# A change to a kernel

A Trainium2 kernel in raw Bass. Each change is traced through the code before it is run; then its result is given, and at the end why.

## The inputs

From the reference program:

~~~python
kernel_name = 'mk_seq_preln_d1_jaxref_r8_167e5a'
~~~

The reference program's inputs, by name, type and shape:

~~~text
L0_attn_x: float32 [2, 1024, 128]
L0_attn_Wq: float32 [128, 128]
L0_attn_bq: float32 [128]
L0_attn_Wk: float32 [128, 128]
L0_attn_bk: float32 [128]
L0_attn_Wv: float32 [128, 128]
L0_attn_bv: float32 [128]
L0_attn_Wo: float32 [128, 128]
L0_attn_bo: float32 [128]
L0_attn_rel_emb: float32 [32, 16]
L0_ffn_router_w: float32 [8, 128]
L0_ffn_router_b: float32 [8]
L0_ffn_w1: float32 [8, 128, 512]
L0_ffn_b1: float32 [8, 512]
L0_ffn_w2: float32 [8, 512, 128]
L0_ffn_b2: float32 [8, 128]
L0_ffn_gamma: float32 [128]
L0_ffn_beta: float32 [128]
~~~

## The kernel

This version passes the check below. Parts that the changes do not touch are left out, as marked.

~~~python
from contextlib import ExitStack
import numpy as np
import concourse.bass as bass
from concourse import mybir
F32 = mybir.dt.float32
BF16 = mybir.dt.bfloat16
FP16 = mybir.dt.float16
ALU = mybir.AluOpType
ACT = mybir.ActivationFunctionType
AX = mybir.AxisListType
B, N, D, H, HD = 2, 1024, 128, 16, 8
F = 512
NBUCKET, MAXDIST = 32, 128
SCALE = float(HD) ** -0.5
EPS = 1e-5
TILES = B * N // 128
TPB = N // 128
HG = 4
GPB = H // HG
G = B * GPB
NPART = 3
HP = HG // 2
KS = (NPART * 2 + 1) * HD
MROW = KS
KST = MROW + 2
IC = 512
NEG = -1.0e30
BSC = 64.0
LSC = 2048.0
MASK16 = -60000.0
BW = 384
NEARU = 240
XC = BW // 128
STEPS = [(ic, jb) for ic in range(N // IC) for jb in range(4 * (ic + 1))]
NSTEP = len(STEPS)
FIRST_STEP = {ic: STEPS.index((ic, 0)) for ic in range(N // IC)}
def step_cols(ic, jb):
    off = max(0, jb * 128 - ic * IC)
    return off, IC - off
def s_units():
    out = []
    for ib in range(TPB):
# ... lines 43 to 49 left out
                        out.append(("far", ib, [2 * q + e for q in range(q0, q0 + nh)], j0, pw, piece))
        for e in range(2):
            out.append(("near", ib, [2 * q + e for q in range(HP)]))
        if ib == 3:
            split0 = len(out) - 1
    out.insert(split0 + 5, ("m", 0))
    out.append(("m", 1))
    return out, split0
UNITS, SPLIT0 = s_units()
NU = len(UNITS)
NSM = 3
JOBS = list(range(NU))
SPLIT = {SPLIT0: 0, NU - 2: 1}
assert NU % NSM == 0
NEAR0, NEAR1 = 176, 240
def near_cols(ic, jb):
    i0 = ic * IC + step_cols(ic, jb)[0]
    out = []
    for c, n in enumerate((NEAR0, NEAR1)):
        end = min(jb * 128 + n, (ic + 1) * IC)
        if end > i0:
            out.append((c, i0 - jb * 128 + 64 - 64 * c, end - i0))
    return out
def order_of(g):
    ks = list(range(NU - 1))
    if g == 0:
        ks.remove(M0)
        ks.insert(M0_FIRST, M0)
    return ks
def stream():
    out = []
    for g in range(G):
        for k in order_of(g):
            if g and k == M1_BEFORE:
                out.append((g - 1, NU - 1))
            out.append((g, k))
    return out + [(G - 1, NU - 1)]
M1_BEFORE = 2
M0 = UNITS.index(("m", 0))
M0_FIRST = SPLIT0 + 3
STREAM = stream()
POS = {gk: n for n, gk in enumerate(STREAM)}
def side(k):
    return UNITS[k][2][0] % 2
UNITS_AT = {
    (0, 1): [(0, (40,)), (1, (0,)), (1, (1,))], (1, 0): [(0, (41,)), (1, (2, 3))], (1, 4): [(1, (4,))],
    (2, 0): [(1, (5,))], (2, 1): [(1, (6,))], (2, 4): [(1, (7, 8))], (3, 4): [(1, (9, 10))], (4, 0): [(1, (11,))],
    (4, 4): [(1, (12, 13))], (5, 0): [(1, (14, 15)), (1, (16,))], (5, 4): [(1, (17,)), (1, (18, 19))],
    (6, 0): [(1, (20,))], (6, 4): [(1, (21, 22))], (7, 0): [(1, (23, 24))], (7, 4): [(1, (25, 26))],
    (8, 0): [(1, (27, 28))], (8, 4): [(1, (29, 30))], (9, 0): [(1, (31, 32))], (9, 4): [(1, (33,))],
    (10, 0): [(1, (34, 35))], (11, 0): [(1, (36, 37))], (11, 3): [(1, (38,))], (11, 6): [(1, (39,))],
}
BATCH1_AT = {0: ("T", 0), 2: ("Q", 0), 3: ("K", 0), 5: ("V", 0), 7: ("T", 1), 9: ("Q", 1), 10: ("K", 1), 12: ("V", 1)}
RECIP_AFTER = (6, 14, 22, 30)
OWN0 = 23
UNITS_AT0 = {
    (-1, 1): [(0, (23, 24))], (-1, 3): [(0, (25,))], (0, 0): [(0, (26, 27)), (0, (28, 29))],
    (0, 2): [(0, (30,)), (0, (31,))], (0, 4): [(0, (32, 33))], (1, 0): [(0, (34, 35)), (0, (36, 37))],
    (1, 2): [(0, (38,))], (1, 3): [(0, (39,))], (2, 0): [(0, (40,))], (2, 1): [(1, (0, 1)), (0, (41,))],
    (2, 3): [(1, (2,)), (1, (3,))], (2, 4): [(1, (4, 5))], (3, 0): [(1, (6,)), (1, (7, 8))], (3, 3): [(1, (9,))],
    (3, 4): [(1, (10, 11))], (4, 2): [(1, (12,))], (5, 0): [(1, (13, 14))], (5, 1): [(1, (15,))],
    (5, 2): [(1, (16,))], (6, 0): [(1, (17, 18))], (6, 4): [(1, (19, 20))], (7, 0): [(1, (21, 22))],
    (7, 4): [(1, (23, 24))], (8, 0): [(1, (25, 26))], (8, 4): [(1, (27, 28))], (9, 0): [(1, (29, 30))],
    (9, 2): [(1, (31,))], (9, 4): [(1, (32, 33))], (10, 3): [(1, (34, 35))], (11, 1): [(1, (36, 37))],
    (11, 4): [(1, (38, 39))],
}
def by_scalar(g, k):
    return g > 0 and UNITS[k][0] == "m"
def reduced(n):
    return sum(not by_scalar(*gk) for gk in STREAM[:max(n + 1, 0)])
def maxima_at(table):
    out = {}
    for (s, gap), jobs in table.items():
        for own, ks in jobs:
            if UNITS[ks[0]][0] == "m":
                out.setdefault((s, gap >= 2), []).append((own, UNITS[ks[0]][1]))
    return out
ON_PE = 2
WITHIN = [("y", 0), ("t", 0), ("h0", 0), ("y", 1), ("h1", 0), ("t", 1), ("h2", 0), ("h3", 0),
          ("h0", 1), ("h1", 1)]
WITHIN_AT = {1: 0, 4: 1, 5: 2, 6: 4, 8: 5, 9: 6, 10: 8, 11: 9}
AFTER = ([("y", 2), ("o", 0), ("h2", 1), ("h3", 1), ("t", 2), ("o", 1), ("y", 3)] + [(f"h{f}", 2) for f in range(4)]
         + [("p", 2), ("t", 3), ("o", 2)] + [(f"h{f}", 3) for f in range(4)] + [("p", 3), ("o", 3)])
TASKS2 = WITHIN + AFTER
def after_banks():
    out, n = [], 0
    for kind, c in AFTER:
        if (kind, c) == ("o", 2):
            out.append(out[AFTER.index(("p", c))])
        else:
            out.append(n % 8)
            n += 1
    return out
BANKS2 = [4 + i % 2 for i in range(len(WITHIN))] + after_banks()
def tasks_at(s):
    if s not in WITHIN_AT:
        return range(0)
    later = [v for k, v in WITHIN_AT.items() if k > s]
    return range(WITHIN_AT[s], min(later) if later else len(WITHIN))
def last_on_bank(n):
    return next((m for m in range(n - 1, -1, -1) if BANKS2[m] == BANKS2[n]), None)
def wait_apart(eng, semaphore, value):
    if not isinstance(value, int):
        value = eng.to_reg(value)
        eng.wait_ge(semaphore, 1)
    eng.wait_ge(semaphore, value)
def build(nc, x, early, late, vectors, table, out):
    ctx = ExitStack()
    with ctx:
        def sb(name, shape, dt=F32):
            return ctx.enter_context(nc.sbuf_tensor(name, shape, dt))
        def sem(name):
            return ctx.enter_context(nc.semaphore(name))
        X = sb("X", [128, TILES, D])
        XN = sb("XN", [128, TILES, D])
        xnT = sb("xnT", [128, B, N])
        QS = sb("QS", [128, B, 2, NPART, N], BF16)
        QA = sb("QA", [128, 2, 2, HP, IC], BF16)
        KA = sb("KA", [128, 2, 2, HP, IC], BF16)
        TT = sb("TT", [128, GPB, HG, NEARU], FP16)
        NBH = sb("NBH", [128, H, 256], BF16)
        VG = sb("VG", [128, TPB, G, HG, 2 * HD])
        PT = sb("PT", [128, 3, HG, IC])
        OT = sb("OT", [128, G, N])
        FM = sb("FM", [128, TPB, HG, 3])
        NM = sb("NM", [128, 2, 16])
        MC = sb("MC", [128, 2, 4, 2, 2, HP], BF16)
        mrow = sb("mrow", [8, 2, IC], BF16)
        junk = sb("junk", [128, NSM, HG, 256], BF16)
        eps = sb("eps", [128, 1])
        idle = sb("idle", [128, IC], BF16)
        idb = sb("idb", [128, 128], BF16)
        flb = sb("flb", [128, 64 + 128], BF16)
        warm = sb("warm", [128, 1])
        tmp4 = sb("tmp4", [128, TILES])
        early_s = sb("early_s", [128, 5 * D + 64 + 8 + 2 * XC])
        wq_s, wk_s, wv_s, idf = (early_s[:, i * D:(i + 1) * D] for i in range(4))
        flp = early_s[:, 4 * D:5 * D + 64]
        cols = early_s[:, 5 * D + 64:5 * D + 72]
        mk_s = early_s[:, 5 * D + 72:5 * D + 72 + 2 * XC].rearrange("p (a c o) -> p a c o", a=2, o=1)
        late_s = sb("late_s", [128, D + 2 * F])
        wo_s, w1_s = late_s[:, 0:D], late_s[:, D:D + F]
        w2_s = late_s[:, D + F:D + 2 * F].rearrange("p (t d) -> p t d", d=D)
        rows = sb("rows", [128, 5, D])
        table_s = sb("table_s", [NBUCKET, H + 2 * BW])
        emb_s = table_s[:, 0:H]
        oh_s = table_s[:, H:H + 2 * BW].rearrange("p (a x) -> p a x", a=2)
        Ff = sb("Ff", [128, XC, H])
        F16 = sb("F16", [128, 2, XC, H], FP16)
        Fr = sb("Fr", [128, XC, H], BF16)
        st6 = sb("st6", [128, TILES, 6])
        mv = sb("mv", [128, TILES, 2])
        sd = sb("sd", [128, TILES])
        rs = sb("rs", [128, TILES])
        U = sb("U", [128, 2, IC])
        Z = sb("Z", [128, 2, IC])
        mhalf = sb("mhalf", [128, 8])
        work = QS[:, :, :, :, :].rearrange("p b q a n -> p (b q a n)").bitcast(F32)
        X1 = work[:, 4 * IC:8 * IC].rearrange("p (t d) -> p t d", d=D)
        T2 = [work[:, 8 * IC:9 * IC], work[:, 9 * IC:10 * IC]] + [
            OT[:, 0:1, c * IC:(c + 1) * IC].rearrange("p o n -> p (o n)") for c in range(2)]
# ... lines 211 to 213 left out
        def hidden(c, f):
            if c % 2 == 0:
                return hid[0][:, f * IC:(f + 1) * IC]
            return hid[1 + f // 2][:, (f % 2) * IC:(f % 2 + 1) * IC]
        R = [PT[:, 1, :, :], OT[:, 4:6, :].rearrange("p g (c n) -> p (g c) n", n=IC)]
        TL = OT[:, 6:8, :].rearrange("p g n -> p (g n)").bitcast(FP16)[:, 0:NEARU * H]
        rev = PT[:, 0, :, :].rearrange("p h n -> p (h n)").bitcast(BF16)
        NUM, DEN = XN, xnT
        ps = ctx.enter_context(nc.psum_tensor("ps", [128, 8, 512], F32))
        ST = ps[:, 0:4, :].rearrange("p (b h) n -> p b h n", b=2)
        SM = ps[:, 4:4 + NSM, :]
        OV = ps[:, 7, :]
        qk_d = nc.dram_tensor("qk_scratch", (2, 2, 2 * G, NPART * HD, HP * IC), BF16, kind="Internal")
        f16_d = nc.dram_tensor("f16_scratch", (2, BW, H), FP16, kind="Internal")
        fr_d = nc.dram_tensor("fr_scratch", (BW, H), BF16, kind="Internal")
# ... lines 229 to 303 left out
        LOADED_Q, LOADED_K = 16 * 6, 16 * 4
        STORED_Q, STORED_K = 16 * HP, 16 * NPART
        LINE = HP * IC
        TILE = NPART * HD * LINE
        SIDE = 2 * G * TILE
        def load_q(eng, g, p, c):
            at = 2 * c * SIDE + 2 * g * TILE
            for e in range(2):
                for u in range(2):
                    r0 = 64 * e + 24 * u
                    eng.dma_start(QA[r0:r0 + 24, p, c, :, :].rearrange("r h n -> r (h n)"),
                                  bass.AP(qk_d, at + e * TILE, [[LINE, NPART * HD], [1, LINE]])
                                  ).then_inc(s_ldqk[p][c], 16)
            for e in range(2):
                eng.dma_start(QA[64 * e + 48:64 * e + KS, p, c, :, :].rearrange("r h n -> r (h n)"),
                              bass.AP(qk_d, at + e * TILE, [[NPART * LINE, HD], [1, LINE]])
                              ).then_inc(s_ldqk[p][c], 16)
        def load_k(eng, g, p, c, done=s_ldqk):
            at = (2 * c + 1) * SIDE + 2 * g * TILE
            for e in range(2):
                eng.dma_start(KA[64 * e:64 * e + 48, p, c, :, :].rearrange("r h n -> r (h n)"),
                              bass.AP(qk_d, at + e * TILE, [[LINE, 2 * HD], [0, NPART], [1, LINE]])
                              ).then_inc(done[p][c], 16)
            for e in range(2):
                eng.dma_start(KA[64 * e + 48:64 * e + KS, p, c, :, :].rearrange("r h n -> r (h n)"),
                              bass.AP(qk_d, at + e * TILE + 2 * HD * LINE, [[LINE, HD], [1, LINE]])
                              ).then_inc(done[p][c], 16)
        def store_rows(eng, b, c, hp, g0, g1, done):
            at = 2 * c * SIDE + b * 2 * GPB * TILE + 2 * g0 * TILE + hp * IC
            eng.dma_start(bass.AP(qk_d, at, [[NPART * LINE, 16 * (g1 - g0)], [LINE, NPART], [1, IC]]),
                          QS[64 * hp + 16 * g0:64 * hp + 16 * g1, b, 0, :, c * IC:(c + 1) * IC]).then_inc(done, 16)
        def store_keys(eng, b, c, a, g0, g1, done):
            at = (2 * c + 1) * SIDE + b * 2 * GPB * TILE + 2 * g0 * TILE + a * HD * LINE
            eng.dma_start(bass.AP(qk_d, at, [[TILE, 2 * (g1 - g0)], [IC, HD * HP], [1, IC]]),
                          QS[32 * g0:32 * g1, b, 1, a, c * IC:(c + 1) * IC]).then_inc(done, 16)
        def move_row(eng, e, p, half, done):
            r0 = 64 * e + MROW
            eng.dma_start(QA[r0:r0 + 2, p, half, :, :], mrow[4 * e:4 * e + 4, half, :]).then_inc(done, 16)
        def gather_den(eng, g, c0, c1, done):
            b, hg = g // GPB, g % GPB
            for h in range(HG):
                r0 = 32 * hg + HD * h
                eng.dma_start(DEN[r0:r0 + HD, b, c0:c1], OT[32 * h + HD:32 * h + 2 * HD, g, c0:c1]).then_inc(done, 16)
        def gather_num(eng, g, c0, c1, done):
            b, hg = g // GPB, g % GPB
            num = NUM[:, b * TPB:(b + 1) * TPB, :].rearrange("p t d -> p (t d)")
            for h in range(HG):
                r0 = 32 * hg + HD * h
                eng.dma_start(num[r0:r0 + HD, c0:c1], OT[32 * h:32 * h + HD, g, c0:c1]).then_inc(done, 16)
        def left_bank(eng, n):
            if n >= 0 and by_scalar(*STREAM[n]):
                g, k = STREAM[n]
                eng.wait_ge(s_mrow[UNITS[k][1]], g)
            else:
                eng.wait_ge(s_smf, NSM + reduced(n))
        def row_of(half):
            return NU - 1 if half else M0
        @block.sync
        def _(sp):
# ... lines 363 to 366 left out
            def store(b, c, qk, g0=0):
                if (b, c, qk) != (0, 0, 0):
                    sp.wait_ge(s_q3[b][qk], c + 1 if b or qk else c)
                for i in range(HP if qk == 0 else NPART):
                    (store_rows if qk == 0 else store_keys)(sp, b, c, i, g0, GPB, s_qst[b][c][qk])
            def move_m(p, half, g):
                left_bank(sp, POS[g, row_of(half)])
                for e in range(2 if g else 1):
                    move_row(sp, e, p, half, s_md[half])
            def gather(g, c0, c1, done):
                gather_den(sp, g, c0, c1, done)
                gather_num(sp, g, c0, c1, done)
# ... lines 379 to 416 left out
            def gather_all(g):
                sp.wait_ge(s_ov, 2 + 2 * (g + 1))
                gather(g, 0, N, s_g[g // GPB])
            def load(g, p, sums=()):
                if g:
                    second_half(g + 1, 1 - p)
                move_m(p, 1, g)
                for k in sums[:1]:
                    gather_all(k)
                move_m(1 - p, 0, g + 1)
                sp.wait_ge(s_str, 2 * NSTEP * g + 2 * (FIRST_STEP[1] + 4))
                if g + 2 == GPB:
                    for c in range(2):
                        sp.wait_ge(s_qst[1][c][0], STORED_Q)
                load_q(sp, g + 2, p, 0)
                for k in sums[1:]:
                    gather_all(k)
            def second_half(g, p):
                sp.wait_ge(s_str, 2 * NSTEP * (g - 1))
                load_q(sp, g, p, 1)
            for r in range(0, G // 2 - 2):
                for p in range(2):
                    load(2 * r + p, p)
            load(G - 4, 0, sums=(0, 1))
            load(G - 3, 1, sums=(2, 3))
            second_half(G - 1, 1)
            move_m(0, 1, G - 2)
# ... lines 444 to 464 left out
        def _(pool):
            def ones(p):
                nc.gpsimd.memset(KA[:, p, :, :, :].rearrange("p c h n -> p (c h n)"), 1.0).then_inc(s_zero, 1)
            def add_bv(b):
                for half in range(2):
                    pool.wait_ge(s_vc, 2 * b + half + 1)
                    v = VG[:, 4 * half:4 * half + 4, b * GPB:(b + 1) * GPB, :, 0:HD].rearrange("p t g h d -> p t (g h) d")
                    bv = rows[:, 0, :].rearrange("p (o x d) -> p o x d", o=1, d=HD)
                    nc.gpsimd.tensor_tensor(v, v, bv.broadcast_to([128, 4, H, HD]), ALU.add).then_inc(s_v, 1)
            def second_batch_norm(k):
                for t in range(4 * k, 4 * k + 4):
                    last = nc.gpsimd.tensor_scalar(XN[:, t, :], X[:, t, :], mv[:, t, 0:1], rs[:, t:t + 1],
                                                   ALU.subtract, ALU.mult)
                last.then_inc(s_xn, 1)
# ... lines 479 to 485 left out
            q = QS[:, 0, 0, :, 0:IC]
            nc.gpsimd.tensor_tensor(q[:, 2, :], R[0][:, 0, :], q[:, 1, :], ALU.subtract).then_inc(s_lo, 1)
            pool.wait_ge(s_zero, 3)
            pool.wait_ge(s_p2, 1)
            pool.wait_ge(s_first[1], 16 * NPART)
            load_k(pool, 0, 0, 0, s_ldk)
            pool.wait_ge(s_rs, 1)
            second_batch_norm(2)
            pool.wait_ge(s_ff, 1)
            nc.gpsimd.tensor_copy(F16[:, 0, :, :], Ff[:, :, :]).then_inc(s_p3, 1)
            pool.wait_ge(s_p3, 1)
            nc.gpsimd.tensor_tensor(Ff[:, :, :], Ff[:, :, :], F16[:, 0, :, :], ALU.subtract).then_inc(s_p3, 1)
            pool.wait_ge(s_p3, 2)
            nc.gpsimd.tensor_scalar(F16[:, 1, :, :], Ff[:, :, :], LSC, None, ALU.mult).then_inc(s_f, 1)
            second_batch_norm(3)
            pool.wait_ge(s_qst[0][1][1], STORED_K)
            load_k(pool, 0, 0, 1, s_ldk)
            pool.wait_ge(s_rows, 16)
            add_bv(0)
            for k in range(4):
                c, qk = k // 2, k % 2
                q = QS[:, 1, qk, :, c * IC:(c + 1) * IC]
                pool.wait_ge(s_r, k + 1)
                nc.gpsimd.tensor_copy(q[:, 0, :], R[1][:, k, :]).then_inc(s_p0, 1)
                pool.wait_ge(s_p0, 3 * k + 1)
                nc.gpsimd.tensor_tensor(R[1][:, k, :], R[1][:, k, :], q[:, 0, :], ALU.subtract).then_inc(s_p0, 1)
                pool.wait_ge(s_p0, 3 * k + 2)
                nc.gpsimd.tensor_copy(q[:, 1, :], R[1][:, k, :]).then_inc(s_p0, 1)
                pool.wait_ge(s_p0, 3 * k + 3)
                nc.gpsimd.tensor_tensor(q[:, 2, :], R[1][:, k, :], q[:, 1, :], ALU.subtract).then_inc(s_q3[1][qk], 1)
                if k == 0:
                    pool.wait_ge(s_qst[0][0][1], STORED_K)
                    load_k(pool, 1, 1, 0, s_ldk)
                    load_k(pool, 1, 1, 1, s_ldk)
            add_bv(1)
            pool.wait_ge(s_xn, 4)
            for t in range(TILES):
                nc.gpsimd.tensor_tensor(X[:, t, :], X[:, t, :], rows[:, 1, :], ALU.add).then_inc(s_xb, 1)
            def split_maxima(g, half):
                v = 2 * (g - 1) + half
                nm3 = NM[:, half, :].rearrange("p (i q e) -> p i e q", q=HP, e=2)
                m0, m1 = (MC[:, half, :, :, q, :] for q in range(2))
                pool.wait_ge(s_nm, v + 1)
                nc.gpsimd.tensor_copy(m0, nm3).then_inc(s_mc, 1)
                pool.wait_ge(s_mc, v + 1)
                nc.gpsimd.tensor_tensor(m1, nm3, m0, ALU.subtract).then_inc(s_ms, 1)
            for g in range(G - 1):
                p = g % 2
                if g:
                    pool.wait_ge(s_str, 2 * NSTEP * g)
                    load_k(pool, g + 1, 1 - p, 1, s_ldk)
                    split_maxima(g, 1)
                split_maxima(g + 1, 0)
                if g + 2 == GPB:
                    for c in range(2):
                        pool.wait_ge(s_qst[1][c][1], STORED_K)
                if g + 2 < G:
                    pool.wait_ge(s_str, 2 * NSTEP * g + 2 * (FIRST_STEP[1] + 4))
                    load_k(pool, g + 2, p, 0, s_ldk)
            split_maxima(G - 1, 1)
            np2 = [1]
            def own(ins):
                np2[0] += 1
                ins.then_inc(s_p2, 1)
                pool.wait_ge(s_p2, np2[0])
            def rstd(c, dst, ready, done, n):
                pool.wait_ge(ready, n)
                v = tmp4[:, 4 * c:4 * c + 4]
                own(nc.gpsimd.tensor_scalar(v, mv[:, 4 * c:4 * c + 4, 1], EPS, None, ALU.add))
                nc.gpsimd.tensor_tensor(dst[:, 4 * c:4 * c + 4], v, mhalf[:, 0:4], ALU.pow).then_inc(done, 1)
            def add_rows(c):
                pool.wait_ge(e_pe["t"], c + 1)
                if c < ON_PE:
                    t = T2[c].rearrange("p (t d) -> p t d", d=D)
                    nc.gpsimd.tensor_tensor(t, t, rows[:, 4:5, :].broadcast_to([128, 4, D]), ALU.add).then_inc(e_tb, 1)
                x1 = X1[:, 4 * c:4 * c + 4, :]
                nc.gpsimd.tensor_tensor(x1, x1, rows[:, 3:4, :].broadcast_to([128, 4, D]), ALU.add).then_inc(e_xb, 1)
            own(nc.gpsimd.memset(tmp4[:, :], 0.0))
            rstd(0, sd, e_v2, e_r2, 1)
            rstd(1, sd, e_v2, e_r2, 2)
            add_rows(0)
            add_rows(1)
            rstd(2, sd, e_v2, e_r2, 3)
            add_rows(2)
            rstd(0, rs, e_v3, e_r3, 1)
            rstd(3, sd, e_v2, e_r2, 4)
            rstd(1, rs, e_v3, e_r3, 2)
            rstd(2, rs, e_v3, e_r3, 3)
        @block.scalar
        def _(act):
            act.dma_start(table_s[:, :], table).then_inc(s_tab, 16)
            act.dma_start(early_s[:, :], early).then_inc(s_early, 16)
            act.wait_ge(s_eps, 1)
            nc.scalar.activation(warm[:, :], eps[:, :], ACT.Sqrt).then_inc(s_warm, 1)
            def turned(b, half):
                act.wait_ge(s_tp, TASK["T", b, half] + 1)
                nc.scalar.copy(xnT[:, b, half * IC:(half + 1) * IC], ps[:, BANK["T", b, half], :]).then_inc(s_xt, 1)
            def first_parts(c):
                for qk in range(2):
                    act.wait_ge(s_tp, TASK["QK"[qk], 0, c] + 1)
                    nc.scalar.activation(QS[:, 0, qk, 0, c * IC:(c + 1) * IC], ps[:, BANK["QK"[qk], 0, c], :],
                                         ACT.Identity, bias=cols[:, qk:qk + 1]).then_inc(s_q1, 1)
            def whole(c):
                for qk in range(2):
                    act.wait_ge(s_tp, TASK["QK"[qk], 1, c] + 1)
                    nc.scalar.activation(R[1][:, 2 * c + qk, :], ps[:, BANK["QK"[qk], 1, c], :],
                                         ACT.Identity, bias=cols[:, qk:qk + 1]).then_inc(s_r, 1)
            def copy_v(b, half):
                act.wait_ge(s_tp, TASK["V", b, half] + 1)
                nc.scalar.copy(VG[:, 4 * half:4 * half + 4, b * GPB:(b + 1) * GPB, :, 0:HD].rearrange("p t g h d -> p t (g h) d"),
                               ps[:, BANK["V", b, half], :].rearrange("p (t x d) -> p t x d", t=4, d=HD)
                               ).then_inc(s_vc, 1)
            def copy_nbh(i):
                act.wait_ge(s_flip, i + 1)
                nc.scalar.copy(NBH[:, :, 32 * i:32 * i + 32],
                               ps[:, FLIP_BANK[i], :].rearrange("p (c h) -> p h c", h=H)).then_inc(s_nbh, 1)
            def deviation(k, n=1):
                act.wait_ge(s_var, k + n)
                nc.scalar.activation(sd[:, 4 * k:4 * (k + n)], mv[:, 4 * k:4 * (k + n), 1], ACT.Sqrt,
                                     bias=eps[:, :]).then_inc(s_sd, 1)
            def copy_tt(hg):
                nc.scalar.copy(TT[:, hg, :, :], TL.rearrange("p (u h) -> p h u", h=H)[:, HG * hg:HG * hg + HG, :]).then_inc(s_tt, 1)
            deviation(0)
            turned(0, 0)
            deviation(1)
            act.wait_ge(s_early, 16)
            first_parts(0)
            act.wait_ge(s_mid, 2)
            store_keys(act, 0, 0, 1, 0, 1, s_first[1])
            act.wait_ge(s_q3[0][1], 1)
            store_keys(act, 0, 0, 2, 0, 1, s_first[1])
            copy_nbh(0)
            turned(0, 1)
            deviation(2, 2)
            copy_nbh(2)
            first_parts(1)
            for i in NBH_ACT[2:]:
                copy_nbh(i)
            for half in range(2):
                copy_v(0, half)
            turned(1, 0)
            act.wait_ge(s_warm, 1)
            nc.scalar.activation(warm[:, :], eps[:, :], ACT.Exp).then_inc(s_warm, 1)
            whole(0)
            copy_v(1, 0)
            turned(1, 1)
            whole(1)
            copy_v(1, 1)
            act.wait_ge(s_tl, 32)
            copy_tt(0)
            left_bank(act, POS[0, M0])
            move_row(act, 1, 0, 0, s_mda[0])
            def exps(g, s):
                off, w = step_cols(*STEPS[s])
                for q in range(2):
                    act.wait_ge(s_str, 2 * NSTEP * g + 2 * s + q + 1)
                    if q == 0:
                        act.wait_ge(s_pv, NSTEP * g + s + 1)
                    nc.scalar.activation(PT[:, s % 3, 2 * q:2 * q + 2, off:off + w],
                                         ST[:, q, :, off:off + w], ACT.Exp).then_inc(s_exp, 1)
            def sums(g, ic):
                act.wait_ge(s_pv, NSTEP * g + 3 + (NSTEP if ic else FIRST_STEP[1]))
                nc.scalar.copy(OT[:, bass.ds(g, 1), ic * IC:(ic + 1) * IC].rearrange("p o n -> p (o n)"),
                               OV[:, :]).then_inc(s_ov, 1)
            def copy_row(g, half):
                act.wait_ge(s_smr, POS[g, row_of(half)] + 1)
                bank = SM[:, POS[g, row_of(half)] % NSM, :]
                nc.scalar.copy(mrow[:, half, :], bank.bitcast(BF16)[0:8, 0:IC]).then_inc(s_mrow[half], 1)
            def rows_of_maxima(g, s, behind, last):
                for own, half in maxima_at(UNITS_AT if g else UNITS_AT0).get((s, behind), []):
                    if g + own and not (own and last):
                        copy_row(g + own, half)
            def group(g, last=False, first=False):
                for s in range(NSTEP):
                    rows_of_maxima(g, s, False, last)
                    if first and s == FIRST_STEP[1] - 1:
                        left_bank(act, POS[0, NU - 1])
                        move_row(act, 1, 0, 1, s_mda[1])
                    if s + 1 < NSTEP:
                        exps(g, s + 1)
                    elif not last:
                        exps(g + 1, 0)
                    rows_of_maxima(g, s, True, last)
                    if first and s + 1 < GPB:
                        copy_tt(s + 1)
                    if s == FIRST_STEP[1] - 1:
                        sums(g, 0)
                    if last:
                        for n in tasks_at(s):
                            task(n)
                sums(g, 1)
            def task(n):
                kind, c = TASKS2[n]
                bank = ps[:, BANKS2[n], :]
                if kind == "t":
                    act.wait_ge(e_pe["t"], c + 1)
                    nc.scalar.copy(tT[:, c % 2, :], bank).then_inc(e_tTs, 1)
                    if c >= ON_PE:
                        nc.scalar.activation(T2[c], bank, ACT.Identity, bias=cols[:, 2:3]).then_inc(e_tc, 1)
                elif kind[0] == "h":
                    f = int(kind[1])
                    act.wait_ge(e_pe["h"], h_count(n))
                    nc.scalar.activation(hidden(c, f), bank, ACT.Relu,
                                         bias=cols[:, 4 + f:5 + f]).then_inc(e_hs, 1)
            exps(0, 0)
            for r in range(0, G // 2 - 1):
                for p in range(2):
                    group(2 * r + p, first=r + p == 0)
            group(G - 2)
            group(G - 1, last=True)
            act.wait_ge(s_ov, 2 + 2 * G)
            gather_num(act, G - 1, IC, N, s_gn)
            for n in range(len(WITHIN), len(TASKS2)):
                task(n)
            act.wait_ge(s_warm, 2)
            nc.scalar.activation(warm[:, :], eps[:, :], ACT.Sqrt).then_inc(s_warm, 1)
            for half in range(2):
                t0 = 12 + 2 * half
                act.wait_ge(e_v3, 4 + half)
                nc.scalar.activation(tmp4[:, t0:t0 + 2], mv[:, t0:t0 + 2, 1], ACT.Sqrt, bias=eps[:, :]).then_inc(e_q3, 1)
        @block.vector
        def _(dve):
            n0 = [0]
            def own(ins):
                n0[0] += 1
                ins.then_inc(s_d0, 1)
                dve.wait_ge(s_d0, n0[0])
            nc.vector.memset(idle[:, :], 0.0).then_inc(s_idle, 1)
            nc.vector.memset(eps[:, :], EPS).then_inc(s_eps, 1)
            nc.vector.memset(OV[:, :], 0.0).then_inc(s_ov, 2)
            nc.vector.memset(FM[:, :, :, :], NEG).then_inc(s_smf, NSM)
            nc.vector.memset(st6[:, :, :], 0.0).then_inc(s_exp, 2)
            dve.wait_ge(s_exp, 2)
            def stats0(k):
                dve.wait_ge(s_x[k], 16)
                for t in range(4 * k, 4 * k + 4):
                    last = nc.vector.bn_stats(st6[:, t, :], X[:, t, :])
                own(last)
                for t in range(4 * k, 4 * k + 4):
                    last = nc.vector.bn_aggr(mv[:, t, :], st6[:, t, :])
                last.then_inc(s_var, 1)
            def norm(k):
                dve.wait_ge(s_sd, k + 1)
                own(nc.vector.reciprocal(rs[:, 4 * k:4 * k + 4], sd[:, 4 * k:4 * k + 4]))
                for t in range(4 * k, 4 * k + 4):
                    last = nc.vector.tensor_scalar(XN[:, t, :], X[:, t, :], mv[:, t, 0:1], rs[:, t:t + 1],
                                                   ALU.subtract, ALU.mult)
                last.then_inc(s_xn, 1)
            def split(c, qk):
                k = c * 2 + qk
                dve.wait_ge(s_q1, k + 1)
                bank = ps[:, BANK["QK"[qk], 0, c], :]
                q = QS[:, 0, qk, :, c * IC:(c + 1) * IC]
                R_ = bank if c else R[0][:, k, :]
                own(nc.vector.scalar_tensor_tensor(R_, bank, cols[:, qk:qk + 1], q[:, 0, :],
                                                   ALU.add, ALU.subtract))
                nc.vector.tensor_copy(q[:, 1, :], R_).then_inc(s_mid, 1)
                if k:
                    dve.wait_ge(s_mid, k + 1)
                    nc.vector.tensor_tensor(q[:, 2, :], R_, q[:, 1, :], ALU.subtract).then_inc(s_q3[0][qk], 1)
            mask = [mk_s[:, a, :, :].broadcast_to([128, XC, H]) for a in range(2)]
            def bias_rows():
                dve.wait_ge(s_tp, TASK["F", 0, 1] + 1)
                nc.vector.scalar_tensor_tensor(Fr[:, :, :], table_of(1), SCALE, mask[1], ALU.mult, ALU.add).then_inc(s_f, 1)
            def bias_columns():
                dve.wait_ge(s_tp, TASK["F", 0, 0] + 1)
                nc.vector.scalar_tensor_tensor(Ff[:, :, :], table_of(0), SCALE / BSC, mask[0],
                                               ALU.mult, ALU.add).then_inc(s_ff, 1)
            def table_of(a):
                return ps[:, BANK["F", 0, a], 0:XC * H].rearrange("p (c h) -> p c h", c=XC)
            def copy_nbh(i):
                dve.wait_ge(s_flip, i + 1)
                nc.vector.tensor_copy(NBH[:, :, 32 * i:32 * i + 32],
                                      ps[:, FLIP_BANK[i], :].rearrange("p (c h) -> p h c", h=H)).then_inc(s_nbd, 1)
# ... lines 760 to 778 left out
            def unit(g, p, k):
                u, n = UNITS[k], POS[g, k]
                bank = SM[:, n % NSM, :]
                if by_scalar(g, k):
                    return
# ... lines 784 to 789 left out
                if u[0] == "far":
                    w, piece = u[4], u[5]
                    nc.vector.tensor_reduce(FM[:, ib, heads[0]:heads[-1] + 1:2, piece],
                                            bank[:, 0:w * len(heads)].rearrange("p (h n) -> p h n", n=w),
                                            AX.X, ALU.max).then_inc(s_smf, 1)
                else:
                    w = 128 if ib == 0 else 256
                    nb = NBH[:, (g % GPB) * HG:(g % GPB + 1) * HG, :]
                    for i, h in enumerate(heads):
                        last = nc.vector.tensor_tensor_reduce(junk[:, n % NSM, i, 0:w], bank[:, i * w:(i + 1) * w],
                                                              nb[:, h, 256 - w:256], 1.0, NEG, ALU.add, ALU.max,
                                                              FM[:, ib, h, 2:3])
                    last.then_inc(s_smf, 1)
                if k in SPLIT:
                    half = SPLIT[k]
                    dve.wait_ge(s_smf, NSM + reduced(n))
                    fm = FM[:, 4 * half:4 * half + 4, :, :].rearrange("p i h q -> p (i h) q")
                    nm = NM[:, half, :]
# ... lines 808 to 818 left out
            def invert_first(i):
                if i == 0:
                    dve.wait_ge(s_g[0], 128 * GPB)
                den = DEN[:, 0, 128 * i:128 * i + 128]
                nc.vector.reciprocal(den, den).then_inc(s_rc, 1)
            dve.wait_ge(s_nbh, len(NBH_ACT))
            dve.wait_ge(s_nbd, len(NBH_DVE))
            for g, k in STREAM:
                unit(g, g % 2, k)
                if g == G - 1 and k in RECIP_AFTER:
                    invert_first(RECIP_AFTER.index(k))
            n2 = [0]
            def own2(ins):
                n2[0] += 1
                ins.then_inc(s_d2, 1)
                dve.wait_ge(s_d2, n2[0])
            def invert(c, part, parts):
                w = IC // parts
                if c >= 2:
                    dve.wait_ge(s_g[1], 128 * (GPB - 1))
                    dve.wait_ge(s_g[c], 128 if c == 2 else 64)
                den = DEN[:, c // 2, (c % 2) * IC + part * w:(c % 2) * IC + (part + 1) * w]
                own2(nc.vector.reciprocal(den, den))
            def normalise(c):
                if c == 0:
                    dve.wait_ge(s_rc, len(RECIP_AFTER))
                if c == 3:
                    dve.wait_ge(s_gn, 64)
                num = NUM[:, 4 * c:4 * c + 4, :].rearrange("p t d -> p (t d)")
                nc.vector.tensor_tensor(num, num, DEN[:, c // 2, (c % 2) * IC:(c % 2 + 1) * IC],
                                        ALU.mult).then_inc(e_at, 1)
            def stats(src, c, done, tiles=range(4)):
                for i in tiles:
                    last = nc.vector.bn_stats(st6[:, 4 * c + i, :], src(i))
                own2(last)
                for i in tiles:
                    last = nc.vector.bn_aggr(mv[:, 4 * c + i, :], st6[:, 4 * c + i, :])
                last.then_inc(done, 1)
            def residual(c):
                dve.wait_ge(e_pe["y"], c + 1)
                nc.vector.tensor_tensor(X1[:, 4 * c:4 * c + 4, :].rearrange("p t d -> p (t d)"),
                                        ps[:, BANKS2[TASKS2.index(("y", c))], :],
                                        X[:, 4 * c:4 * c + 4, :].rearrange("p t d -> p (t d)"), ALU.add).then_inc(e_x1, 1)
                dve.wait_ge(e_x1, c + 1)
                stats(lambda i: X1[:, 4 * c + i, :], c, e_v2)
            def norm2(c):
                dve.wait_ge(e_r2, c + 1)
                for i in range(4):
                    t = 4 * c + i
                    last = nc.vector.tensor_scalar(T2[c][:, i * 128:(i + 1) * 128], X1[:, t, :], mv[:, t, 0:1],
                                                   sd[:, t:t + 1], ALU.subtract, ALU.mult)
                last.then_inc(e_t, 1)
            def add_rows_last():
                x1 = X1[:, 12:16, :]
                nc.vector.tensor_tensor(x1, x1, rows[:, 3:4, :].broadcast_to([128, 4, D]), ALU.add).then_inc(e_xb, 1)
            def tiles_of(c, half):
                return range(4) if c < 3 else range(2 * half, 2 * half + 2)
            def ffn_bank(c, half):
                return ps[:, BANKS2[TASKS2.index(("p" if (c, half) == (3, 0) else "o", c))], :]
            def ffn_sum(c, half=0):
                if c == 3 and half == 0:
                    dve.wait_ge(e_pe["p"], 2)
                else:
# ... lines 882 to 893 left out
            def scaled(c, half=0):
                dve.wait_ge(e_v3, c + half + 1)
                if c >= 2 and half == 0:
                    dve.wait_ge(e_out[c % 2], 16)
                for i in tiles_of(c, half):
                    u = U[:, c % 2, i * 128:(i + 1) * 128]
                    z = (Z[:, c % 2, :] if c < ON_PE else ffn_bank(c, half))[:, i * 128:(i + 1) * 128]
                    last = nc.vector.scalar_tensor_tensor(u, z, mv[:, 4 * c + i, 0:1], rows[:, 2, :],
                                                          ALU.subtract, ALU.mult)
                last.then_inc(e_sc, 1)
# ... lines 904 to 948 left out
        def _(pe):
            def task_f(a):
                for c in range(XC):
                    last = nc.tensor.matmul(ps[:, BANK["F", 0, a], c * H:(c + 1) * H],
                                            oh_s[:, a, c * 128:(c + 1) * 128], emb_s[:, :],
                                            start=True, stop=True)
                last.then_inc(s_tp, 1)
            def task_t(b, half):
                pe.wait_ge(s_xn, 2 * b + half + 1)
                for i in range(4):
                    last = nc.tensor.transpose(ps[:, BANK["T", b, half], i * 128:(i + 1) * 128],
                                               XN[:, b * TPB + 4 * half + i, :], idf[:, :])
                last.then_inc(s_tp, 1)
            def task_qk(b, c, qk):
                pe.wait_ge(s_xt, 2 * b + c + 1)
                nc.tensor.matmul(ps[:, BANK["QK"[qk], b, c], :], (wq_s, wk_s)[qk][:, :],
                                 xnT[:, b, c * IC:(c + 1) * IC], start=True, stop=True).then_inc(s_tp, 1)
            def task_v(b, half):
                for i in range(4):
                    j0 = (4 * half + i) * 128
                    last = nc.tensor.matmul(ps[:, BANK["V", b, half], i * 128:(i + 1) * 128],
                                            xnT[:, b, j0:j0 + 128], wv_s[:, :], start=True, stop=True)
                last.then_inc(s_tp, 1)
            def task_flip(i):
                if i >= 4:
                    by_act = i - 4 in NBH_ACT
                    pe.wait_ge(s_nbh if by_act else s_nbd, (NBH_ACT if by_act else NBH_DVE).index(i - 4) + 1)
                nc.tensor.matmul(ps[:, FLIP_BANK[i], :], flb[:, 64:192], rev[:, 512 * i:512 * i + 512],
                                 start=True, stop=True).then_inc(s_flip, 1)
            def keep_busy(bank, count):
                for _ in range(count):
                    nc.tensor.matmul(ps[:, bank, :], idle[:, 0:128], idle[:, :], start=True, stop=True)
            def second_batch(kind, half):
                if kind == "T":
                    task_t(1, half)
                elif kind == "V":
                    pe.wait_ge(s_r, half + 1)
                    task_v(1, half)
                else:
                    qk = "QK".index(kind)
                    if half == 0:
                        pe.wait_ge(s_vc, qk + 1)
                    task_qk(1, half, qk)
# ... lines 992 to 1018 left out
            def operands(p, half, n):
                pe.wait_ge(s_ldqk[p][half], LOADED_Q * n)
                pe.wait_ge(s_ldk[p][half], LOADED_K * n)
            def row_maxima(g, k):
                u, n = UNITS[k], POS[g, k]
                bank, half = SM[:, n % NSM, :], u[1]
                left_bank(pe, n - NSM)
                pe.wait_ge(s_ms, 2 * g + half + 1)
                for i in range(4):
                    last = nc.tensor.transpose(bank.bitcast(BF16)[0:8, i * 128:(i + 1) * 128],
                                               MC[:, half, i, :, :, :].rearrange("p e q h -> p (e q h)"), idb[:, :])
                last.then_inc(s_smr, 1)
            def pieces_of(k):
                u = UNITS[k]
                ib = u[1]
                if u[0] == "far":
                    j0, w = u[3], u[4]
                else:
                    j0, w = max(0, ib - 1) * 128, 128 if ib == 0 else 256
                cuts = [(j0, w)] if j0 // IC == (j0 + w - 1) // IC else [(j0, IC - j0), (IC, j0 + w - IC)]
                return [(i * w + j - j0, ib, h // 2, j, nj) for i, h in enumerate(u[2]) for j, nj in cuts]
            def job(g, p, *ks):
                if UNITS[ks[0]][0] == "m":
                    row_maxima(g, ks[0])
                    return
                for k in ks:
                    left_bank(pe, POS[g, k] - NSM)
                pieces = [pieces_of(k) for k in ks]
                ahead = max(len(pieces[0]) - len(pieces[-1]), 0)
                for m in range(max(len(x) for x in pieces)):
                    for k, x in zip(ks, pieces):
                        i = m if k == ks[0] else m - ahead
                        if not 0 <= i < len(x):
                            continue
                        at, ib, q, j, nj = x[i]
                        r0 = 64 * side(k)
                        last = nc.tensor.matmul(SM[:, POS[g, k] % NSM, at:at + nj],
                                                QA[r0:r0 + KS, p, ib // 4, q, (ib % 4) * 128:(ib % 4 + 1) * 128],
                                                KA[r0:r0 + KS, p, j // IC, q, j % IC:j % IC + nj],
                                                start=True, stop=True)
                        if k == ks[0] and i == len(x) - 1 and len(ks) > 1:
                            first_end = last
                if len(ks) > 1:
                    first_end.then_inc(s_smr, 1)
                last.then_inc(s_smr, 1)
            def scores(g, p, s, q):
                ic, jb = STEPS[s]
                off, w = step_cols(ic, jb)
                near = near_cols(ic, jb)
                if q == 0 and jb == 0:
                    pe.wait_ge(s_md[ic], 32 * g + 16)
                    pe.wait_ge(s_mda[ic], 16)
                pe.wait_ge(s_exp, 2 * NSTEP * g + 2 * s + q + 1)
                for e in range(2):
                    last = nc.tensor.matmul(ST[:, q, e, off:off + w],
                                            KA[64 * e:64 * e + KST, p, jb // 4, q, (jb % 4) * 128:(jb % 4 + 1) * 128],
                                            QA[64 * e:64 * e + KST, p, ic, q, off:off + w], start=True, stop=not near,
                                            skip_group_check=True)
                if not near:
                    last.then_inc(s_str, 1)
            def biases(hg, s, q):
                ic, jb = STEPS[s]
                off, w = step_cols(ic, jb)
                near = near_cols(ic, jb)
                if not near:
                    return
                for h in range(2 * q, 2 * q + 2):
                    for c, u0, n in near:
                        for e in range(2):
                            r0 = 64 * c + 32 * e
                            last = nc.tensor.matmul(ST[r0:r0 + 32, q, h % 2, off:off + n], flb[:, 32 * e:32 * e + 32],
                                                    TT[:, hg, h, u0:u0 + n], start=False, stop=True,
                                                    skip_group_check=True)
                last.then_inc(s_str, 1)
            def values(g, p, s):
                ic, jb = STEPS[s]
                off, w = step_cols(ic, jb)
                if jb == 0:
                    pe.wait_ge(s_ov, 2 * g + ic + 2)
                pe.wait_ge(s_exp, 2 * NSTEP * g + 2 * s + 4)
                for h in range(HG):
                    last = nc.tensor.matmul(OV[32 * h:32 * h + 2 * HD, off:off + w], VG[:, jb, g, h, :],
                                            PT[:, s % 3, h, off:off + w], start=(jb == 0),
                                            stop=(jb == 4 * ic + 3), skip_group_check=True)
                last.then_inc(s_pv, 1)
            def task(n):
                kind, c = TASKS2[n]
                bank = ps[:, BANKS2[n], :]
                if n == 0:
                    pe.wait_ge(s_late, 16)
                    for i in range(NSM):
                        left_bank(pe, len(STREAM) - 1 - i)
                if BANKS2[n] >= 6 and n < len(WITHIN) + 8:
                    pe.wait_ge(s_ov, 2 + 2 * G)
                m = last_on_bank(n)
                if m is not None and (kind, c) != ("o", 2):
                    k, cm = TASKS2[m]
                    if k[0] == "h":
                        pe.wait_ge(e_hs, h_count(m))
                    else:
                        by = {"y": e_x1, "t": e_tTs, "o": e_z, "p": e_z}[k]
                        late = cm >= ON_PE and k in "top"
                        assert not (late and k in "op")
                        pe.wait_ge(e_tc if late else by, cm + 1 - ON_PE * late)
                if kind == "y":
                    pe.wait_ge(e_at, c + 1)
                    for i in range(4):
                        last = nc.tensor.matmul(bank[:, i * 128:(i + 1) * 128], NUM[:, 4 * c + i, :], wo_s[:, :],
                                                start=True, stop=True)
                elif kind == "t":
                    pe.wait_ge(e_t, c + 1)
                    for i in range(4):
                        last = nc.tensor.transpose(bank[:, i * 128:(i + 1) * 128], T2[c][:, i * 128:(i + 1) * 128], idf[:, :])
                elif kind[0] == "h":
                    f = int(kind[1])
                    pe.wait_ge(e_tTs, c + 1)
                    last = nc.tensor.matmul(bank, w1_s[:, f * 128:(f + 1) * 128], tT[:, c % 2, :], start=True, stop=True)
                else:
                    tiles = range(4) if c < 2 else range(2) if kind == "p" else range(2, 4)
                    for k, (i, f) in enumerate((i, f) for i in tiles for f in range(4)):
                        if f == 0 and c >= ON_PE:
                            pe.wait_ge(e_tc, c + 1 - ON_PE)
                            nc.tensor.matmul(bank[:, i * 128:(i + 1) * 128], T2[c][:, i * 128:(i + 1) * 128], idf[:, :],
                                             start=True, stop=False, skip_group_check=True)
                        if k < 4:
                            pe.wait_ge(e_hs, h_count(TASKS2.index((f"h{f}", c))))
                        last = nc.tensor.matmul(bank[:, i * 128:(i + 1) * 128], hidden(c, f)[:, i * 128:(i + 1) * 128],
                                                w2_s[:, f, :], start=(f == 0 and c < ON_PE), stop=(f == 3),
                                                skip_group_check=True)
                last.then_inc(e_pe[kind[0]], 1)
            def group(g, p, load, last=False, first=False):
                def s_units_at(s, gap):
                    for later, ks in (UNITS_AT0 if first else UNITS_AT).get((s, gap), []):
                        if later and last:
                            continue
                        for k in ks:
                            if later and k in HALF_UNITS:
                                operands(1 - p, HALF_UNITS[k], load)
                        job(g + later, 1 - p if later else p, *ks)
                if first:
                    for q in range(2):
                        scores(0, 0, 0, q)
                        s_units_at(-1, q + 1)
                    for q in range(2):
                        biases(0, 0, q)
                        s_units_at(-1, q + 3)
                for s in range(NSTEP):
                    if s + 1 < NSTEP:
                        at = (g, p, s + 1)
                    else:
                        at = None if last else (g + 1, 1 - p, 0)
                        if g + 1 < GPB:
                            pe.wait_ge(s_tt, g + 2)
                    s_units_at(s, 0)
                    if at:
                        scores(*at, 0)
                    s_units_at(s, 1)
                    if at:
                        scores(*at, 1)
                    s_units_at(s, 2)
                    if at:
                        biases(at[0] % GPB, at[2], 0)
                    s_units_at(s, 3)
                    if at:
                        biases(at[0] % GPB, at[2], 1)
                    s_units_at(s, 4)
                    if s == 0 and g % GPB == 0:
                        pe.wait_ge(s_v, 2 + 2 * (g // GPB))
                        pe.wait_ge(s_zero, 3)
                    values(g, p, s)
                    s_units_at(s, 6)
                    if last:
                        for n in tasks_at(s):
                            task(n)
            HALF_UNITS = {0: 0, min(k for k, u in enumerate(UNITS) if u[0] != "m" and u[1] >= 4): 1}
            pe.wait_ge(s_q3[0][0], 1)
            pe.wait_ge(s_q3[0][1], 2)
            pe.wait_ge(s_cst, 2)
            pe.wait_ge(s_nbh, len(NBH_ACT))
            pe.wait_ge(s_nbd, len(NBH_DVE))
            for n, k in enumerate(order_of(0)[:OWN0]):
                if n in BATCH1_AT:
# ... lines 1201 to 1215 left out
            group(G - 1, 1, 0, last=True)
            for n in range(len(WITHIN), len(TASKS2)):
                if n == len(WITHIN):
                    pe.wait_ge(s_exp, 2 + 2 * NSTEP * G)
                task(n)
def h_count(n):
    return sum(k[0] == "h" for k, _ in TASKS2[:n + 1])
def stage0_tasks():
    order = [("F", 0, 1), ("T", 0, 0), ("Q", 0, 0), ("K", 0, 0), ("F", 0, 0),
             ("T", 0, 1), ("Q", 0, 1), ("K", 0, 1), ("V", 0, 0), ("V", 0, 1)]
    for half in range(2):
        order += [(kind, 1, half) for kind in "TQKV"]
    bank = {("F", 0, 1): 6, ("F", 0, 0): 5}
    bank.update({("T", 0, 0): 0, ("T", 0, 1): 3, ("Q", 0, 0): 2, ("K", 0, 0): 3, ("Q", 0, 1): 4,
                 ("K", 0, 1): 5, ("V", 0, 0): 2, ("V", 0, 1): 3,
                 ("T", 1, 0): 0, ("T", 1, 1): 1, ("Q", 1, 0): 2, ("K", 1, 0): 3, ("Q", 1, 1): 0,
                 ("K", 1, 1): 1, ("V", 1, 0): 2, ("V", 1, 1): 3})
    return {t: n for n, t in enumerate(order)}, bank
TASK, BANK = stage0_tasks()
FLIP_BANK = [6, 7, 0, 1, 6, 7, 0, 1]
NBH_ACT, NBH_DVE = (0, 2, 4, 5, 6, 7), (1, 3)
def _bucket(n):
    n = np.asarray(n)
    exact = NBUCKET // 2
    large = exact + (np.log(np.maximum(n, 1).astype(np.float32) / np.float32(exact))
                     / np.float32(np.log(MAXDIST / exact)) * np.float32(NBUCKET - exact)).astype(np.int32)
    return np.where(n < exact, np.maximum(n, 0), np.minimum(large, NBUCKET - 1))
# ... lines 1243 to 1262 left out
def kernel(L0_attn_x, L0_attn_Wq, L0_attn_bq, L0_attn_Wk, L0_attn_bk, L0_attn_Wv, L0_attn_bv, L0_attn_Wo,
# ... lines 1264 to 1288 left out
    for k, a in arrays.items():
        ins[k] = nc.dram_tensor("in_" + k, a.shape, _mybir.dt.from_np(a.dtype), kind="ExternalInput").ap()
        feed["in_" + k] = a
    out = nc.dram_tensor("out_0", (B, N, D), F32, kind="ExternalOutput").ap()
# ... lines 1293 to 1296 left out
~~~

## The check

Each version is built for the chip and then run in the instruction-level simulator with its race detector on. The run must end, and the outputs must be finite and agree with the reference within bounds. A version can fail by a data race, a semaphore race, a deadlock, NaN or inf, wrong values, a read of memory that it has not written, or a refusal by the build. The simulator fills memory that was never written with NaN and refuses most reads of bytes that still belong to an earlier tile.

## Change 1, to the kernel above

~~~diff
--- before.py
+++ after.py
@@ -126,9 +126,9 @@
     return out
 ON_PE = 2
 WITHIN = [("y", 0), ("t", 0), ("h0", 0), ("y", 1), ("h1", 0), ("t", 1), ("h2", 0), ("h3", 0),
-          ("h0", 1), ("h1", 1)]
-WITHIN_AT = {1: 0, 4: 1, 5: 2, 6: 4, 8: 5, 9: 6, 10: 8, 11: 9}
-AFTER = ([("y", 2), ("o", 0), ("h2", 1), ("h3", 1), ("t", 2), ("o", 1), ("y", 3)] + [(f"h{f}", 2) for f in range(4)]
+          ("y", 2), ("h0", 1), ("h1", 1)]
+WITHIN_AT = {0: 0, 3: 1, 4: 2, 5: 3, 6: 4, 7: 5, 8: 6, 9: 7, 10: 8, 11: 9}
+AFTER = ([("o", 0), ("h2", 1), ("h3", 1), ("t", 2), ("o", 1), ("y", 3)] + [(f"h{f}", 2) for f in range(4)]
          + [("p", 2), ("t", 3), ("o", 2)] + [(f"h{f}", 3) for f in range(4)] + [("p", 3), ("o", 3)])
 TASKS2 = WITHIN + AFTER
 def after_banks():
@@ -562,8 +562,8 @@
                 nc.gpsimd.tensor_tensor(x1, x1, rows[:, 3:4, :].broadcast_to([128, 4, D]), ALU.add).then_inc(e_xb, 1)
             own(nc.gpsimd.memset(tmp4[:, :], 0.0))
             rstd(0, sd, e_v2, e_r2, 1)
+            add_rows(0)
             rstd(1, sd, e_v2, e_r2, 2)
-            add_rows(0)
             add_rows(1)
             rstd(2, sd, e_v2, e_r2, 3)
             add_rows(2)
@@ -670,10 +670,11 @@
                         copy_tt(s + 1)
                     if s == FIRST_STEP[1] - 1:
                         sums(g, 0)
+                    if s == NSTEP - 1:
+                        sums(g, 1)
                     if last:
                         for n in tasks_at(s):
                             task(n)
-                sums(g, 1)
             def task(n):
                 kind, c = TASKS2[n]
                 bank = ps[:, BANKS2[n], :]
@@ -1106,11 +1107,11 @@
                 bank = ps[:, BANKS2[n], :]
                 if n == 0:
                     pe.wait_ge(s_late, 16)
-                    for i in range(NSM):
-                        left_bank(pe, len(STREAM) - 1 - i)
                 if BANKS2[n] >= 6 and n < len(WITHIN) + 8:
                     pe.wait_ge(s_ov, 2 + 2 * G)
                 m = last_on_bank(n)
+                if m is None and 4 <= BANKS2[n] < 4 + NSM:
+                    left_bank(pe, len(STREAM) - NSM + BANKS2[n] - 4)
                 if m is not None and (kind, c) != ("o", 2):
                     k, cm = TASKS2[m]
                     if k[0] == "h":
~~~

### Trace

1. The hunks, in order.
- WITHIN gains ("y", 2) at index 8 and has 11 tasks. WITHIN_AT becomes {0:0, 3:1, 4:2, 5:3, 6:4, 7:5, 8:6, 9:7, 10:8, 11:9}. AFTER loses ("y", 2). All of BANKS2 from index 8 on can shift.
- Pool: `add_rows(0)` moves ahead of `rstd(1, sd, ...)`. It touches T2[0], X1 chunk 0, sd, and e_tb, e_xb, e_r2.
- Scalar: `sums(g, 1)` moves inside the loop at s == NSTEP-1, before the tasks. It touches OV (bank 7), OT and s_ov.
- PE task: the three `left_bank` waits at n == 0 go. Each of banks 4 to 6 now gets one at its first task.

2. New banks. WITHIN takes 4 + i%2: y0 4, t0 5, h00 4, y1 5, h10 4, t1 5, h20 4, h30 5, y2 4, h01 5, h11 4. AFTER starts at n=11: o0 0, h21 1, h31 2, t2 3, o1 4, y3 5, h02 6, h12 7, h22 0, h32 1, p2 2, t3 3, o2 2 (copied from p2), h03 4, h13 5, h23 6, h33 7, p3 0, o3 1. tasks_at(0) = {y0}, tasks_at(3) = {t0}, tasks_at(10) = {y2}, tasks_at(11) = {h01, h11}. Every index from 0 to 10 is issued once.

3. Do the split `left_bank` waits name the right units? The M1_BEFORE note and UNITS_AT give NU = 42, so len(STREAM) = 336. Positions 333, 334, 335 are (7,39), (7,40), (7,41), in banks 4, 5, 6. The new call is `left_bank(pe, len(STREAM) - NSM + BANKS2[n] - 4)`.
- y0 (n=0, bank 4) waits for 333, issued in group 6.
- t0 (n=1, bank 5) waits for 334. Its job runs at (0,1) of group 7, well before s=3.
- h02 (n=17, bank 6) is the first task on that bank, so m is None and it waits s_mrow[1] >= 7. Scalar's `copy_row` for g = 1..7 gives exactly 7.

Nothing is written under a live reader.

4. Would the old waits have mattered for y0 at s=0? The old one for 335 would wait on job 41, issued at (1,0), after y0. The new form leaves that out, so y0 needs only 333, s_late and `e_at >= 1`. Vector reaches its tail after unit 40; PE issued that job at gap 1 of s=0, and y0 comes after `values`. `normalise(0)` waits s_rc >= 4, from `invert_first`, which needs s_g[0] = 512. Those gathers of groups 0 to 3 sit in `load(4..)` and `load(5..)` and were finished or finishable before group 7. No later PE work is in that printed chain.

5. Last-on-bank waits through WITHIN:
- h00 waits e_x1 >= 1; y1 e_tTs >= 1; h10 e_hs >= 1; t1 e_x1 >= 2.
- h20 waits e_hs >= 2; h30 e_tTs >= 2; y2 e_hs >= 3 (h20); h01 e_hs >= 4.
- h11 waits e_x1 >= 3.

Scalar evacuates t0 at s=3, h00 at 4, h10 at 6, t1 at 7, h20 at 8, h30 at 9, each before PE's dependent slot needs it. Scalar's exps(s+1) come before its tasks at s, and PE's scores(s+1) and values(s) come before its own, so no turn waits backwards. The order among h tasks is unchanged, so h_count stays consistent.

6. Waits through AFTER.
- Banks 0 to 3 are covered by `s_exp >= 2 + 2*NSTEP*G` at n = 11.
- o1 on bank 4 waits h11 (e_hs 6); y3 on bank 5 waits h01 (5).
- The guard `BANKS2[n] >= 6 and n < len(WITHIN) + 8` is n < 19, and covers h02 (17) and h12 (18). Bank 7 therefore waits s_ov = 18.
- h22 waits e_z >= 1; h32 h21; p2 h31; t3 e_tc >= 1 (t2); h03 e_z >= 2; h13 e_x1 >= 4; h23 and h33 wait h02 and h12; p3 h22; o3 h32.

The assertion about late "o"/"p" never fires, since the only o predecessors are o0 and o1.

7. y2 at s=10: can its input exist while PE stands there? It needs `e_at >= 3`, hence `invert(2)`: s_g[1] >= 384 and s_g[2] >= 128. Groups 4 to 6 need s_ov up to 16. The first half of group 7 needs sums(7,0), at Scalar's s=3, giving s_ov 17. If anything ahead of it on Sync or Vector needed s_ov 18, PE would hang, because values(11) follows y2. `s_g[c], 128 if c == 2 else 64` counts the first half on its own semaphore, apart from the second half (s_g[3], s_gn). The Sync tail and the Vector tail that call these are left out, so their order is not settled here.

8. h11 waits for residual(2) on Vector. If `ffn_sum(0)` preceded `residual(2)` there, it would wait for o0, which follows h11: a cycle. Previously y2 had bank 0 and its first dependent was h12, after o0, so the old code tolerated either order. The old PE order put y2 before o0, and Pool has rstd(2, sd) before rstd(0, rs); both fit residual(2) first. The Vector tail is not printed, so this remains a risk, not a finding.

9. Scalar's moved `sums(g, 1)`. For g < 7 the sequence at s=11 is exps(g+1,0), rows, sums, exactly as before. For g=7 it waits s_pv = 3 + 96, met by values(11), which PE issues before h01. values(11) needs the exps for step 11, issued at Scalar's s=10. The move also frees s_ov = 18 before Scalar waits for h11, so a Vector wait on s_g[3] between normalise(2) and residual(2) would be harmless. `gather_num` still follows with its s_ov wait.

10. Pool. `add_rows(0)` waits e_pe["t"] >= 1, i.e. t0, which needs e_t 1 and e_r2 1; `rstd(0)` has been issued. PE has t0 ahead of y1, so t0 cannot depend on residual(1) or rstd(1). T2[0] is rewritten only after the transpose has read it, and X1 chunk 0 only after norm2(0). Counts in np2, e_r2 and e_xb are not disturbed.

11. Memory reached earlier: y0's result goes to X1, and t0 and h00 outputs are one step sooner. X1 and T2[0] lie in QS, whose stores ended long before. The definitions of tT and hid are left out. The h01/h11 writes stay at s=11, and h21/h31 stay in AFTER. y2's reader looks up its bank by `TASKS2.index(("y", c))`, so it follows to bank 4. norm2(2) writes OT group 0, gathered before s_g[0] reached 512.

12. Weighing. The bank handovers, counts and Pool order all close. The riskiest new access is h11 on bank 4 after y2, closed by `e_x1 >= 3` if Vector runs residual(2) before ffn_sum(0). The other exposure is y2's wait inside the loop. Either would show as a deadlock. The printed lines point to a consistent order, so a pass is the forecast.

Verdict before the run: it passes the check (chance of passing: 78 in 100).

### Result

The version passed the check.

## Why change 1 passed

A near version deadlocked:

~~~text
DeadlockException: Deadlock detected!
simulate(): machine quiescent with 28 timeline(s) still parked — deadlock:
  core 0 I-1167: parked on SemWait { wait: SyncWait { sync_type: semaphore, id: 164, ant_name: Some("s_smr"), wait_mode: sem_ge_imm, wait_value: Some(336), wait_reg: None }, receive_overhead_ns: 8 }
  core 0 I-2195: parked on SemWait { wait: SyncWait { sync_type: semaphore, id: 185, ant_name: Some("e_pe_y"), wait_mode: sem_ge_imm, wait_value: Some(1), wait_reg: None }, receive_overhead_ns: 7 }
[cut]
~~~

From that version to this one:

~~~diff
--- before.py
+++ after.py
@@ -1108,9 +1108,9 @@
                 if n == 0:
                     pe.wait_ge(s_late, 16)
-                    for i in range(NSM):
-                        left_bank(pe, len(STREAM) - 1 - i)
                 if BANKS2[n] >= 6 and n < len(WITHIN) + 8:
                     pe.wait_ge(s_ov, 2 + 2 * G)
                 m = last_on_bank(n)
+                if m is None and 4 <= BANKS2[n] < 4 + NSM:
+                    left_bank(pe, len(STREAM) - NSM + BANKS2[n] - 4)
                 if m is not None and (kind, c) != ("o", 2):
                     k, cm = TASKS2[m]
~~~

The easiest place to break is y0, which moves from s=1 to s=0 in group 7. UNITS_AT issues job 41, the `("m", 1)` unit, on PE at `(1, 0)`, so y0 now precedes it on the same in-order queue. This version keeps y0 safe with `left_bank(pe, len(STREAM) - NSM + BANKS2[n] - 4)`. For bank 4 that is position 333, unit (7, 39), issued by PE in group 6. Bank 5 waits for 334 at t0 (s=3), and bank 6 for 335 at h02 (n=17). Each bank is still drained before its first task writes it.

The near version keeps the loop `left_bank(pe, len(STREAM) - 1 - i)` at n == 0. Its first call is position 335, which becomes `s_mrow[1]` >= 7. Scalar's `copy_row` gives that only after `s_smr` >= 336, which needs job 41, behind y0 on PE. The message shows the `s_smr` wait for 336 and an `e_pe_y` wait for 1, likely Vector's `residual(0)`. The original kernel had the same loop but ran y0 at s=1, after job 41. The rule comes from the code: an engine must not wait for something that only its own later instruction can cause.

On a chip. No chip run of this version is shown, and a pass in the simulator leaves that open.

The trace in hindsight. The forecast was right. Steps 3 and 4 decided it, naming job 41 "issued at (1,0), after y0" as the wait left out.

Step 11 is false in "The h01/h11 writes stay at s=11": the old `10: 8` put h01 at s=10, so h01 moves to 11 and only h11 stays.

Step 8 is false in "its first dependent was h12": t2 comes earlier and needs `e_t` >= 3 from norm2(2), so residual(2) too; h12 was only the next task on bank 0. Both t2 and h12 follow o0, so the step's conclusion stands.

Steps 7 and 8 rested on the unprinted Sync and Vector tails; the pass settles both doubts for the simulator.

To carry over. When a task moves earlier in an in-order engine's stream, check each wait at its head against the instructions of that same engine that now follow it, through any other engine in the chain. When one joint wait is split per bank, recount which last user each bank's first task waits for.
